# A change to a kernel

A Trainium2 kernel in Tile. Each change is traced through the code before it is run; then its result is given, and at the end why.

## The inputs

From the reference program:

~~~python
kernel_name = 'mk_recurrent_d2_jaxref_r8_4ca49e'
~~~

The reference program's inputs, by name, type and shape:

~~~text
L0_attn_x: float32 [2, 1024, 256]
L0_attn_W_Q: float32 [256, 256]
L0_attn_W_K: float32 [128, 256]
L0_attn_W_V: float32 [128, 256]
L0_attn_W_O: float32 [256, 256]
L0_ffn_lut: float32 [16]
L0_ffn_gate_idx: int32 [688, 256]
L0_ffn_up_idx: int32 [688, 256]
L0_ffn_down_idx: int32 [256, 688]
L1_attn_Wx: float32 [256, 256]
L1_attn_Ww: float32 [256, 256]
L1_attn_bw: float32 [256]
L1_attn_Wk: float32 [256, 256]
L1_attn_Wv: float32 [256, 256]
L1_attn_Wr: float32 [256, 256]
L1_attn_Wout: float32 [256, 256]
L1_attn_gamma: float32 [256]
L1_attn_beta: float32 [256]
L1_ffn_gate_w: float32 [8, 256]
L1_ffn_expert_gate: float32 [8, 176, 256]
L1_ffn_expert_up: float32 [8, 176, 256]
L1_ffn_expert_down: float32 [8, 256, 176]
L1_ffn_shared_gate: float32 [352, 256]
L1_ffn_shared_up: float32 [352, 256]
L1_ffn_shared_down: float32 [256, 352]
~~~

## The kernel

This version passes the check below. Parts that the changes do not touch are left out, as marked.

~~~python
import math
from contextlib import ExitStack
import numpy as np
import concourse.bass as bass
import concourse.tile as tile
from concourse import mybir
from concourse.bass import ts
from concourse._compat import with_exitstack
F32 = mybir.dt.float32
I32 = mybir.dt.int32
AF = mybir.ActivationFunctionType
ALU = mybir.AluOpType
AX = mybir.AxisListType
P = 128
B = 2
S = 1024
NT = B * S
NTC = NT // P
CPB = S // P
E = 256
KC = E // P
NBLK = NT // 512
BC = 512 // P
EPS = 1e-5
HD = 16
KV = 8
SLOT = 32
NQT = 4
HS = 24
INTER = 688
LUT = 16
F0 = [(i * P, min(P, INTER - i * P)) for i in range((INTER + P - 1) // P)]
NF0 = len(F0)
NLEV = 7
NE = 8
EI = 176
EXP_CH = NE * EI
SH_CH = 2 * EI
MOE_CH = EXP_CH + SH_CH
F1 = [(i * P, min(P, MOE_CH - i * P)) for i in range((MOE_CH + P - 1) // P)]
NF1 = len(F1)
NFE = EXP_CH // P
C_ID, C_SEL, C_LEV, C_ST = 0, P, 2 * P, 2 * P + 8 * P
C_PRIO = C_ST + P
C_ALL = C_PRIO + NE
@with_exitstack
def two_layer_kernel(
    ctx: ExitStack,
    tc: tile.TileContext,
    x_d,
    wqkv_d,
    wo_d,
    rope_d,
    lut_d,
    idx_d,
    w1_d,
    gb_d,
# ... lines 58 to 66 left out
):
    nc = tc.nc
    pers = ctx.enter_context(tc.tile_pool(name="pers", bufs=1))
    big = ctx.enter_context(tc.tile_pool(name="big", bufs=3, space=bass.MemoryType.PSUM))
    acc = ctx.enter_context(tc.tile_pool(name="acc", bufs=2, space=bass.MemoryType.PSUM))
    def bank2(name):
        return big.tile([P, 2, 512], F32, tag="big", name=name)
    def bank1(name):
        return acc.tile([P, 512], F32, tag="acc", name=name)
    xs = pers.tile([P, NTC, E], F32, name="xs")
    x_v = x_d.rearrange("(c p) e -> p c e", p=P)
    for n in range(NBLK):
        nc.sync.dma_start(xs[:, ts(n, BC), :], x_v[:, ts(n, BC), :])
    cst = pers.tile([P, C_ALL], F32, name="cst")
    nc.gpsimd.dma_start(cst, cst_d)
    ident = cst[:, C_ID : C_ID + P]
    densel = cst[:, C_SEL : C_SEL + P]
    levels = cst[:, C_LEV : C_LEV + 8 * P]
    after = cst[:, C_ST : C_ST + P]
    prio = cst[:, C_PRIO : C_PRIO + NE]
    epst = pers.tile([P, 1], F32, name="epst")
    nc.vector.memset(epst, EPS)
    onet = pers.tile([P, 1], F32, name="onet")
    nc.vector.memset(onet, 1.0)
    xnT = pers.tile([P, KC, NT], F32, name="xnT")
    s_sb = pers.tile([P, NTC, E], F32, name="s_sb")
    small = ctx.enter_context(tc.tile_pool(name="small", bufs=2))
    def row_stats(mv, src, name):
        st = small.tile([P, 6], F32, tag="bst", name=f"bst_{name}", bufs=4)
        nc.vector.bn_stats(st, src)
        nc.vector.bn_aggr(mv, st)
    def inv_std(mv, n, name):
        sd = small.tile([P, NTC], F32, tag="sd", name=f"sd_{name}")
        nc.scalar.activation(sd[:, :n], mv[:, :n, 1], AF.Sqrt, bias=epst)
        rstd = small.tile([P, NTC], F32, tag="rstd", name=f"rstd_{name}")
        nc.vector.reciprocal(rstd[:, :n], sd[:, :n])
        return rstd
    def norm_stats(rows, name):
        mv = small.tile([P, NTC, 2], F32, tag="mv", name=f"mv_{name}")
        for k, src in enumerate(rows):
            row_stats(mv[:, k, :], src, f"{name}_{k}")
        return mv, inv_std(mv, len(rows), name)
    def normalize(out, src, mv, rstd, k):
        nc.vector.tensor_scalar(
            out, src, mv[:, k, 0:1], rstd[:, k : k + 1], ALU.subtract, ALU.mult
        )
    def transpose_block(srcs, name):
        ps = bank2(name)
        for kc in range(KC):
            for k, s in enumerate(srcs):
                nc.tensor.transpose(ps[:, kc, ts(k, P)], s[:, ts(kc, P)], ident)
        return ps
    with tc.tile_pool(name="ffw", bufs=1) as ffw:
        wlut = ffw.tile([P, 2 * KC * INTER + NF0 * E], F32, name="wlut")
        wg0 = wlut[:, 0 : KC * INTER].rearrange("p (k f) -> p k f", k=KC)
        wu0 = wlut[:, KC * INTER : 2 * KC * INTER].rearrange("p (k f) -> p k f", k=KC)
        wd0 = wlut[:, 2 * KC * INTER :].rearrange("p (k f) -> p k f", k=NF0)
        with tc.tile_pool(name="att", bufs=1) as att, tc.tile_pool(
            name="att2", bufs=2
        ) as att2:
            wqkv = att.tile([P, KC, 512], F32, name="wqkv")
            nc.scalar.dma_start(wqkv, wqkv_d)
            rope = att.tile([P, 2, CPB, 8], F32, name="rope")
            nc.scalar.dma_start(rope, rope_d)
            lut = att.tile([P, LUT], F32, name="lut")
            nc.gpsimd.dma_start(lut, lut_d)
            wo = att.tile([P, NQT, E], F32, name="wo")
            nc.gpsimd.dma_start(wo, wo_d)
            for n in range(NBLK):
                tcs = list(range(n * BC, (n + 1) * BC))
                mv, rstd = norm_stats([xs[:, t, :] for t in tcs], f"a{n}")
                rows = []
                for k, t in enumerate(tcs):
                    xn = att2.tile([P, E], F32, tag="xn", name=f"xn0_{t}", bufs=4)
                    normalize(xn, xs[:, t, :], mv, rstd, k)
                    rows.append(xn)
                ps = transpose_block(rows, f"xnTp_{n}")
                nc.scalar.copy(xnT[:, :, ts(n, 512)], ps)
            LSTEP = wlut.shape[1] // 16
            codes = {}
            def decode(piece, j):
                at = slice(piece * LSTEP, (piece + 1) * LSTEP)
                if j == 0:
                    codes[piece] = att2.tile([P, LSTEP], I32, tag="idx", name=f"idx_{piece}")
                    nc.sync.dma_start(codes[piece], idx_d[:, at])
                dst = wlut[:, at]
                if j:
                    dst = att2.tile([P, LSTEP], F32, tag="pick", name=f"pick_{piece}_{j}")
                nc.vector.tensor_scalar(
                    dst, codes[piece], float(j), lut[:, j : j + 1], ALU.is_equal, ALU.mult
                )
                if j:
                    nc.gpsimd.tensor_tensor(wlut[:, at], wlut[:, at], dst, ALU.add)
            vpad = att.tile([P, NTC, KV, SLOT], F32, name="vpad")
            nc.gpsimd.memset(vpad, 0.0)
            nc.gpsimd.memset(vpad[:, :, :, HD : HD + 1], 1.0)
            knat = []
            for k in range(2):
                kn = att.tile([P, KV, SLOT], F32, name=f"knat{k}")
                nc.gpsimd.memset(kn, 0.0)
                nc.gpsimd.memset(kn[:, :, HD : HD + 1], -1.0)
                knat.append(kn)
            def prepare(b):
                qn = att2.tile([P, CPB, 2 * KV, SLOT], F32, tag="qn", name=f"qn_{b}")
                nc.gpsimd.memset(qn, 0.0)
                kT = att2.tile([P, 2, S], F32, tag="kT", name=f"kT_{b}")
                for c in range(CPB):
                    t = b * CPB + c
                    ps = bank1(f"qkv_{t}")
                    for kc in range(KC):
                        nc.tensor.matmul(
                            ps,
                            xnT[:, kc, ts(t, P)],
                            wqkv[:, kc, :],
                            start=(kc == 0),
                            stop=(kc == KC - 1),
                        )
                    nc.scalar.copy(
                        vpad[:, t, :, 0:HD],
                        ps[:, 384:512].rearrange("p (k d) -> p k d", d=HD),
                    )
                    qk = ps[:, 0:384].rearrange("p (h d) -> p h d", d=8)
                    cs = att2.tile([P, 2, HS, 8], F32, tag="cs", name=f"cs_{t}")
                    sn = att2.tile([P, 2, HS, 8], F32, tag="sn", name=f"sn_{t}")
                    for dst, which in ((cs, 0), (sn, 1)):
                        nc.vector.tensor_tensor(
                            dst.rearrange("p a h d -> p (a h) d"),
                            qk,
                            rope[:, which, c : c + 1, :].to_broadcast([P, 2 * HS, 8]),
                            ALU.mult,
                        )
                    kn = knat[c % 2]
                    for dst, hs in (
                        (qn[:, c, :, :], slice(0, 2 * KV)),
                        (kn, slice(2 * KV, HS)),
                    ):
                        nc.gpsimd.tensor_tensor(
                            dst[:, :, 0:8], cs[:, 0, hs, :], sn[:, 1, hs, :], ALU.subtract
                        )
                        nc.gpsimd.tensor_tensor(
                            dst[:, :, 8:16], cs[:, 1, hs, :], sn[:, 0, hs, :], ALU.add
                        )
                    pk = bank1(f"kTp_{t}")
                    for j in range(2):
                        nc.tensor.transpose(pk[:, ts(j, P)], kn[:, ts(j, 4), :], ident)
                    nc.scalar.copy(
                        kT[:, :, ts(c, P)], pk[:, 0:256].rearrange("p (j s) -> p j s", j=2)
                    )
                return qn, kT
            groups = [(b, T) for b in range(B) for T in range(NQT)]
            qns, kTs, ctxs = {}, {}, {}
            def turn_queries(g, tag):
                b, T = groups[g]
                ps = bank2(f"{tag}p_{g}")
                for c in range(CPB):
                    nc.tensor.transpose(
                        ps[:, c // 4, ts(c % 4, P)], qns[b][:, c, ts(T, 4), :], ident
                    )
                qT = att2.tile([P, 2, 512], F32, tag=tag, name=f"{tag}_{g}")
                nc.scalar.copy(qT, ps)
                return qT
            def find_max(g, qT, u):
                b, T = groups[g]
                c, i = divmod(u, 4)
                at = slice(SLOT * i, SLOT * (i + 1))
                ps = bank2(f"mx_{g}_{u}")
                for h in range(2):
                    nc.tensor.matmul(
                        ps[:, h, :],
                        qT[at, c // 4, ts(c % 4, P)],
                        kTs[b][at, T // 2, ts(h, 512)],
                        start=True,
                        stop=True,
                    )
                nc.vector.tensor_reduce(
                    qns[b][:, c, 4 * T + i, HD : HD + 1], ps, AX.XY, ALU.max
                )
            def weigh(g, qT, u):
                b, T = groups[g]
                h, c, pair = u // 16, (u // 2) % 8, u % 2
                ps = bank2(f"sc_{g}_{u}")
                for k in range(2):
                    i = 2 * pair + k
                    at = slice(SLOT * i, SLOT * (i + 1))
                    nc.tensor.matmul(
                        ps[:, k, :],
                        kTs[b][at, T // 2, ts(c, P)],
                        qT[at, h, :],
                        start=True,
                        stop=True,
                    )
                e = att2.tile([P, 2, 512], F32, tag="e", name=f"e_{g}_{u}")
                nc.scalar.activation(e, ps, AF.Exp, scale=1.0 / math.sqrt(E))
                return e
            def gather(g, u, e, cx):
                b, T = groups[g]
                c, pair = (u // 2) % 8, u % 2
                for k in range(2):
                    i = 2 * pair + k
                    nc.tensor.matmul(
                        cx[SLOT * i : SLOT * (i + 1), :],
                        vpad[:, b * CPB + c, 4 * (T // 2) + i, :],
                        e[:, k, :],
                        start=(c == 0),
                        stop=(c == CPB - 1),
                    )
            def finish(g, h, cx):
                b, T = groups[g]
                cs = att2.tile([P, 512], F32, tag="cxs", name=f"cxs_{g}_{h}", bufs=1)
                nc.vector.tensor_copy(cs, cx)
                pd = bank1(f"den_{g}_{h}")
                nc.tensor.matmul(pd, densel, cs, start=True, stop=True)
                rd = att2.tile([P, 512], F32, tag="rd", name=f"rd_{g}_{h}", bufs=1)
                nc.vector.reciprocal(rd, pd)
                nc.gpsimd.tensor_tensor(ctxs[b][:, T, ts(h, 512)], cs, rd, ALU.mult)
            def project(b):
                for c in range(CPB):
                    t = b * CPB + c
                    ps = bank1(f"so_{t}")
                    for T in range(NQT):
                        nc.tensor.matmul(
                            ps[:, 0:E],
                            ctxs[b][:, T, ts(c, P)],
                            wo[:, T, :],
                            start=(T == 0),
                            stop=(T == NQT - 1),
                        )
                    nc.scalar.copy(s_sb[:, t, :], ps[:, 0:E])
            qns[0], kTs[0] = prepare(0)
            before = turn_queries(0, "qTa")
            for u in range(32):
                find_max(0, before, u)
            qns[1], kTs[1] = prepare(1)
            for g in range(len(groups)):
                b, T = groups[g]
                if T == 0:
                    ctxs[b] = att.tile([P, NQT, S], F32, tag="ctx", name=f"ctx_{b}")
                qT = turn_queries(g, "qTb")
                ahead = g + 1 < len(groups)
                if ahead:
                    before = turn_queries(g + 1, "qTa")
                last = None
                cx = None
                for u in range(32):
                    e = weigh(g, qT, u)
                    if ahead:
                        find_max(g + 1, before, u)
                    if last is not None:
                        gather(g, u - 1, last, cx)
                        if u == 16:
                            finish(g, 0, cx)
                    if u % 16 == 0:
                        cx = bank1(f"cx_{g}_{u // 16}")
                    last = e
                    decode(2 * g + u // 16, u % 16)
                gather(g, 31, last, cx)
                finish(g, 1, cx)
                if T == NQT - 1:
                    project(b)
        with tc.tile_pool(name="ff0", bufs=2) as ff0:
            for n in range(NBLK):
                hT = ff0.tile([P, NF0, 512], F32, tag="hT", name=f"h0_{n}")
                for f, (lo, sz) in enumerate(F0):
                    ps = bank2(f"gu0_{n}_{f}")
                    for which, w in ((0, wg0), (1, wu0)):
                        for kc in range(KC):
                            nc.tensor.matmul(
                                ps[:sz, which, :],
                                w[:, kc, lo : lo + sz],
                                xnT[:, kc, ts(n, 512)],
                                start=(kc == 0),
                                stop=(kc == KC - 1),
                            )
                    sg = ff0.tile([P, 512], F32, tag="sg", name=f"sg0_{n}_{f}")
                    nc.scalar.activation(sg[:sz], ps[:sz, 0, :], AF.Silu)
                    nc.vector.tensor_tensor(hT[:sz, f, :], sg[:sz], ps[:sz, 1, :], ALU.mult)
                for k in range(BC):
                    t = n * BC + k
# ... lines 345 to 353 left out
                    g = ff0.tile([P, E], F32, tag="g", name=f"g0_{t}")
                    nc.scalar.activation(g, po[:, 0:E], AF.Silu)
                    sgt = ff0.tile([P, E], F32, tag="sgt", name=f"sgt0_{t}")
                    nc.gpsimd.tensor_tensor(sgt, s_sb[:, t, :], g, ALU.mult)
                    nc.gpsimd.tensor_tensor(xs[:, t, :], xs[:, t, :], sgt, ALU.add)
    moe = ctx.enter_context(tc.tile_pool(name="moe", bufs=1))
    wg1 = moe.tile([P, KC, MOE_CH], F32, name="wg1")
    wu1 = moe.tile([P, KC, MOE_CH], F32, name="wu1")
    esel = moe.tile([NE, EXP_CH], F32, name="esel")
    comb = moe.tile([P, NTC, NE], F32, name="comb")
    with tc.tile_pool(name="rec", bufs=1) as rec, tc.tile_pool(name="rec2", bufs=2) as rec2:
        gate = rec.tile([P, KC, NE], F32, name="gate")
        nc.sync.dma_start(gate, gate_d)
        gb = rec.tile([P, 2, KC], F32, name="gb")
        nc.sync.dma_start(gb, gb_d)
        w1 = rec.tile([P, KC, 6, E], F32, name="w1")
        nc.sync.dma_start(w1, w1_d)
        bw = rec.tile([P, E], F32, name="bw")
        nc.sync.dma_start(bw, bw_d)
        msk = rec.tile([P, NLEV, P], I32, name="msk")
# ... lines 374 to 377 left out
        def normed(t, name):
            xn = rec2.tile([P, E], F32, tag="xn", name=name, bufs=4)
            normalize(xn, xs[:, t, :], mva, ra, t)
            return xn
        mva, ra = norm_stats([xs[:, t, :] for t in range(NTC)], "b")
        mvb = small.tile([P, NTC, 2], F32, tag="mvb", name="mvb", bufs=1)
# ... lines 384 to 401 left out
        RS = [P, NTC, NE]
        def wide(ap):
            return ap.unsqueeze(2).to_broadcast(RS)
        def rt(name, shape=RS):
            return rec.tile(shape, F32, name=name)
# ... lines 407 to 416 left out
        tops, hots = [], []
# ... lines 418 to 437 left out
        def block(n):
            rows, tcs = [], list(range(n * BC, (n + 1) * BC))
            for t in tcs:
                xn = normed(t, f"xn1b_{t}")
                x2 = rec2.tile([P, E], F32, tag="x2", name=f"x2_{t}", bufs=4)
# ... lines 443 to 445 left out
            x2T = rec.tile([P, KC, 512], F32, tag="x2T", name=f"x2T_{n}")
            for kc in range(KC):
# ... lines 448 to 454 left out
                )
            def project_T(which, name):
                pp = bank2(name)
                for m in range(KC):
                    for kc in range(KC):
                        nc.tensor.matmul(
                            pp[:, m, :],
                            w1[:, kc, which, ts(m, P)],
                            x2T[:, kc, :],
                            start=(kc == 0),
                            stop=(kc == KC - 1),
                        )
                return pp
            wxT = rec.tile([P, KC, 512], F32, tag="tmp", name=f"wxT_{n}")
            nc.vector.tensor_copy(wxT, project_T(0, f"wxp_{n}"))
            rT = rec2.tile([P, KC, 512], F32, tag="rT", name=f"rT_{n}")
            nc.scalar.activation(rT, project_T(1, f"rp_{n}"), AF.Sigmoid)
            kT = rec2.tile([P, KC, 512], F32, tag="kT1", name=f"kT1_{n}")
            nc.vector.tensor_copy(kT, project_T(2, f"kp_{n}"))
            kv = rec2.tile([P, BC, 2 * E], F32, tag="kv", name=f"kv_{n}")
            z = rec2.tile([P, BC, E], F32, tag="z", name=f"z_{n}")
# ... lines 476 to 495 left out
            az = rec.tile([P, BC, E], F32, tag="tmp", name=f"az_{n}")
# ... lines 497 to 501 left out
        st, blocks = [], {}
        for b in range(B):
            s = rec.tile([P, 2, P], F32, name=f"state{b}")
            nc.gpsimd.memset(s, 0.0)
            st.append(s)
        for c in range(CPB):
            for b in range(B):
# ... lines 509 to 515 left out
                for m in range(2):
# ... lines 517 to 525 left out
                    d = rec2.tile([P, 8, P], F32, tag=f"dec{m}", name=f"d_{t}_{m}")
# ... lines 527 to 529 left out
                    k = rec2.tile([P, NLEV, P], F32, tag=f"kdec{m}", name=f"k_{t}_{m}")
# ... lines 531 to 536 left out
                    end = rec2.tile([P, 1], F32, tag=f"end{m}", name=f"end_{t}_{m}")
# ... lines 538 to 546 left out
                kend = rec2.tile([P, E], F32, tag="kend", name=f"ke_{t}")
                nc.scalar.activation(kend, pe[:, 0:E], AF.Exp, scale=-1.0)
                nc.gpsimd.tensor_tensor(kend, kend, kv[:, k4, 0:E], ALU.mult)
                w = rec2.tile([P, 2, 2, P], F32, tag="w", name=f"w_{t}")
# ... lines 551 to 595 left out
                yT = rec2.tile([P, 2, P], F32, tag="yT", name=f"yT_{t}")
# ... lines 597 to 623 left out
    with tc.tile_pool(name="ff1", bufs=2) as ff1:
        out_v = out_d.rearrange("(c p) e -> p c e", p=P)
        wd1 = ff1.tile([P, NF1, E], F32, name="wd1", bufs=1)
        nc.sync.dma_start(wd1, wd_d)
        for n in range(NBLK):
            combT = ff1.tile([NE, 512], F32, tag="combT", name=f"combT_{n}")
# ... lines 630 to 635 left out
            hT = ff1.tile([P, NF1, 512], F32, tag="hT1", name=f"h1_{n}")
            for f, (lo, sz) in enumerate(F1):
# ... lines 638 to 647 left out
                sg = ff1.tile([P, 512], F32, tag="sg1", name=f"sg1_{n}_{f}")
# ... lines 649 to 660 left out
            for k in range(BC):
# ... lines 662 to 671 left out
                g = ff1.tile([P, E], F32, tag="g1", name=f"g1_{t}")
                nc.scalar.activation(g, po[:, 0:E], AF.Silu)
                nc.gpsimd.tensor_tensor(g, s_sb[:, t, :], g, ALU.mult)
                o = ff1.tile([P, E], F32, tag="o", name=f"o_{t}")
                nc.gpsimd.tensor_tensor(o, xs[:, t, :], g, ALU.add)
                nc.sync.dma_start(out_v[:, t, :], o)
def _chunks(w, n):
    return np.ascontiguousarray(w.reshape((n, P) + w.shape[1:]).swapaxes(0, 1))
def _qkv_rows():
    q = np.empty((2, 2 * KV, 8), np.int64)
    k = np.empty((2, KV, 8), np.int64)
    for half in range(2):
# ... lines 684 to 692 left out
    return q, k, v
def _constants():
    f = np.float32
    pos = np.arange(S, dtype=f)
    freq = f(1.0) / np.power(f(10000.0), np.arange(0, 8, dtype=f) * f(2.0) / f(HD))
    ang = (pos[:, None] * freq[None, :]).astype(f)
    rope = np.stack([_chunks(np.cos(ang).astype(f), CPB), _chunks(np.sin(ang).astype(f), CPB)], 1)
# ... lines 700 to 715 left out
    cst[:, C_PRIO:] = np.arange(NE, 0, -1)
    esel = np.zeros((NE, EXP_CH), f)
    esel[np.arange(EXP_CH) // EI, np.arange(EXP_CH)] = 1.0
    return rope, cst, esel, msk
def _arrays(i):
    rq, rk, rv = _qkv_rows()
    wq, wk, wv = i["L0_attn_W_Q"], i["L0_attn_W_K"], i["L0_attn_W_V"]
    qk = np.concatenate([wq[rq], wk[rk]], axis=1).reshape(384, E)
    wqkv = np.concatenate([qk, wv[rv].reshape(P, E)], axis=0).T
    wo = np.zeros((P, NQT, E), np.float32)
    for T in range(NQT):
        for s in range(4):
            head = (4 * (T // 2) + s) * 2 + T % 2
            wo[SLOT * s : SLOT * s + HD, T, :] = i["L0_attn_W_O"][:, head * HD : (head + 1) * HD].T
    down = np.zeros((NF0 * P, E), i["L0_ffn_down_idx"].dtype)
    down[:INTER] = i["L0_ffn_down_idx"].T
    idx = np.concatenate(
        [
            _chunks(i["L0_ffn_gate_idx"].T, KC).reshape(P, -1),
            _chunks(i["L0_ffn_up_idx"].T, KC).reshape(P, -1),
            _chunks(down, NF0).reshape(P, -1),
        ],
        axis=1,
    )
    w1 = np.stack([i[f"L1_attn_{n}"] for n in ("Wx", "Wr", "Wk", "Wv", "Ww", "Wout")], axis=1)
    gb = np.stack([i["L1_attn_gamma"].reshape(KC, P).T, i["L1_attn_beta"].reshape(KC, P).T], 1)
    def rows(experts, shared):
        return np.concatenate([i[experts].reshape(EXP_CH, E), i[shared]], axis=0).T
    wd = np.zeros((NF1 * P, E), np.float32)
    wd[:EXP_CH] = i["L1_ffn_expert_down"].transpose(0, 2, 1).reshape(EXP_CH, E)
    wd[EXP_CH:MOE_CH] = i["L1_ffn_shared_down"].T
    rope, cst, esel, msk = _constants()
    arrays = {
        "x": i["L0_attn_x"].reshape(NT, E),
# ... lines 750 to 766 left out
def kernel(**inputs):
# ... lines 768 to 771 left out
    args = [
        nc.dram_tensor(n, a.shape, mybir.dt.from_np(a.dtype), kind="ExternalInput").ap()
        for n, a in arrays.items()
    ]
    out = nc.dram_tensor("out_x", (NT, E), F32, kind="ExternalOutput").ap()
# ... lines 777 to 781 left out
~~~

## The check

Each version is built for the chip and then run in the instruction-level simulator with its race detector on. The run must end, and the outputs must be finite and agree with the reference within bounds. A version can fail by a data race, a semaphore race, a deadlock, NaN or inf, wrong values, a read of memory that it has not written, or a refusal by the build. The simulator fills memory that was never written with NaN and refuses most reads of bytes that still belong to an earlier tile. Tile gives a tile its slot at its first write; tiles of one tag take their slots in the order in which the code first writes them, while other ready work may be reordered; a deadlock over slots is found when the kernel is built.

## Change 1, to the kernel above

~~~diff
--- before.py
+++ after.py
@@ -31,6 +31,7 @@
 LUT = 16
 F0 = [(i * P, min(P, INTER - i * P)) for i in range((INTER + P - 1) // P)]
 NF0 = len(F0)
+WLUT = 2 * KC * INTER + NF0 * E
 NLEV = 7
 NE = 8
 EI = 176
@@ -43,6 +44,307 @@
 C_ID, C_SEL, C_LEV, C_ST = 0, P, 2 * P, 2 * P + 8 * P
 C_PRIO = C_ST + P
 C_ALL = C_PRIO + NE
+def attention(nc, tc, xs, xnT, s_sb, wlut, ident, epst, wqkv_d, rope_d, lut_d, idx_d, wo_d):
+    with ExitStack() as st:
+        att = st.enter_context(tc.tile_pool(name="att", bufs=1))
+        att2 = st.enter_context(tc.tile_pool(name="att2", bufs=2))
+        psum = bass.MemoryType.PSUM
+        one = st.enter_context(tc.tile_pool(name="one", bufs=3, space=psum))
+        two = st.enter_context(tc.tile_pool(name="two", bufs=2, space=psum))
+        ctxp = st.enter_context(tc.tile_pool(name="ctxp", bufs=1, space=psum))
+        st.enter_context(tc.manual_schedule())
+        def bank(name):
+            return one.tile([P, 512], F32, tag="one", name=name)
+        wqkv = att.tile([P, KC, 512], F32, name="wqkv")
+        nc.scalar.dma_start(wqkv, wqkv_d)
+        rope = att.tile([P, 2, CPB, 8], F32, name="rope")
+        nc.scalar.dma_start(rope, rope_d)
+        lut = att.tile([P, LUT], F32, name="lut")
+        nc.gpsimd.dma_start(lut, lut_d)
+        wo = att.tile([P, KC, E], F32, name="wo")
+        nc.gpsimd.dma_start(wo, wo_d)
+        knat = []
+        for k in range(4):
+            kn = att.tile([P, KV, SLOT], F32, name=f"knat{k}")
+            nc.gpsimd.memset(kn, 0.0)
+            nc.gpsimd.memset(kn[:, :, HD : HD + 1], -1.0)
+            knat.append(kn)
+        qns, kTs = [], []
+        for b in range(B):
+            qns.append(att.tile([P, NQT, CPB, 4, SLOT], F32, name=f"qn{b}"))
+            kTs.append(att.tile([P, 2, S], F32, name=f"kT{b}"))
+        vpad = att.tile([P, NTC, KV, SLOT], F32, name="vpad")
+        nc.gpsimd.memset(qns[0], 0.0)
+        nc.gpsimd.memset(vpad[:, 0:CPB], 0.0)
+        nc.gpsimd.memset(vpad[:, 0:CPB, :, HD : HD + 1], 1.0)
+        nc.gpsimd.memset(qns[1], 0.0)
+        nc.gpsimd.memset(vpad[:, CPB:NTC], 0.0)
+        nc.gpsimd.memset(vpad[:, CPB:NTC, :, HD : HD + 1], 1.0)
+        mvs, rstds = [], []
+        def stats(b):
+            mv = att.tile([P, CPB, 2], F32, name=f"mv_a{b}")
+            for c in range(CPB):
+                bst = att2.tile([P, 6], F32, tag="bst", name=f"bst_a{b}_{c}", bufs=4)
+                nc.vector.bn_stats(bst, xs[:, b * CPB + c, :])
+                nc.vector.bn_aggr(mv[:, c, :], bst)
+            rstd = att.tile([P, CPB], F32, name=f"rstd_a{b}")
+            nc.scalar.activation(rstd, mv[:, :, 1], AF.Sqrt, bias=epst)
+            nc.vector.reciprocal(rstd, rstd)
+            mvs.append(mv)
+            rstds.append(rstd)
+        xns, rots = {}, {}
+        def norm(b, c):
+            t = b * CPB + c
+            xn = att2.tile([P, E], F32, tag="xn", name=f"xn0_{t}", bufs=4)
+            nc.vector.tensor_scalar(
+                xn, xs[:, t, :], mvs[b][:, c, 0:1], rstds[b][:, c : c + 1], ALU.subtract, ALU.mult
+            )
+            xns[t] = xn
+        def turn_x(b, c):
+            t = b * CPB + c
+            ps = bank(f"xnTp_{t}")
+            for kc in range(KC):
+                for k in range(2):
+                    nc.tensor.transpose(
+                        ps[:, (2 * kc + k) * P : (2 * kc + k + 1) * P], xns[t + k][:, ts(kc, P)], ident
+                    )
+            nc.scalar.copy(
+                xnT[:, :, t * P : (t + 2) * P], ps.rearrange("p (k s) -> p k s", k=KC)
+            )
+        def qkv(b, c):
+            t = b * CPB + c
+            ps = bank(f"qkv_{t}")
+            for kc in range(KC):
+                nc.tensor.matmul(
+                    ps, xnT[:, kc, ts(t, P)], wqkv[:, kc, :], start=(kc == 0), stop=(kc == KC - 1)
+                )
+            qk = ps[:, 0:384].rearrange("p (h d) -> p h d", d=8)
+            cs = att2.tile([P, 2, HS, 8], F32, tag="cs", name=f"cs_{t}", bufs=1)
+            sn = att2.tile([P, 2, HS, 8], F32, tag="sn", name=f"sn_{t}", bufs=1)
+            for dst, which in ((cs, 0), (sn, 1)):
+                nc.vector.tensor_tensor(
+                    dst.rearrange("p a h d -> p (a h) d"),
+                    qk,
+                    rope[:, which, c : c + 1, :].to_broadcast([P, 2 * HS, 8]),
+                    ALU.mult,
+                )
+            nc.scalar.copy(
+                vpad[:, t, :, 0:HD], ps[:, 384:512].rearrange("p (k d) -> p k d", d=HD)
+            )
+            kn = knat[c % 4]
+            for dst, hs in (
+                (kn, slice(2 * KV, HS)),
+                (qns[b][:, :, c], slice(0, 2 * KV)),
+            ):
+                def heads(a):
+                    return a if dst is kn else a.rearrange("p (t i) d -> p t i d", i=4)
+                nc.gpsimd.tensor_tensor(
+                    dst[..., 0:8], heads(cs[:, 0, hs, :]), heads(sn[:, 1, hs, :]), ALU.subtract
+                )
+                nc.gpsimd.tensor_tensor(
+                    dst[..., 8:16], heads(cs[:, 1, hs, :]), heads(sn[:, 0, hs, :]), ALU.add
+                )
+        def turn_k(b, c):
+            pk = bank(f"kTp_{b}_{c}")
+            pkv = pk.rearrange("p (j k s) -> p j k s", j=2, k=2)
+            for j in range(2):
+                for k in range(2):
+                    nc.tensor.transpose(
+                        pkv[:, j, k, :], knat[(c + k) % 4][:, ts(j, 4), :], ident
+                    )
+            nc.scalar.copy(
+                kTs[b][:, :, c * P : (c + 2) * P], pk.rearrange("p (j s) -> p j s", j=2)
+            )
+        LSTEP = WLUT // 8
+        codes = {}
+        def decode(piece, j):
+            at = slice(piece * LSTEP, (piece + 1) * LSTEP)
+            if j == 0:
+                codes[piece] = att2.tile([P, LSTEP], I32, tag="idx", name=f"idx_{piece}")
+                nc.sync.dma_start(codes[piece], idx_d[:, at])
+            dst = wlut[:, at]
+            if j:
+                dst = att2.tile([P, LSTEP], F32, tag="pick", name=f"pick_{piece}_{j}")
+            nc.vector.tensor_scalar(
+                dst, codes[piece], float(j), lut[:, j : j + 1], ALU.is_equal, ALU.mult
+            )
+            if j:
+                nc.gpsimd.tensor_tensor(wlut[:, at], wlut[:, at], dst, ALU.add)
+        GROUPS = B * NQT
+        UNITS = 16 * GROUPS
+        qTs, tops, es, cxs, cts, ctxs = {}, {}, {}, {}, {}, {}
+        def turn_q(g, h, tag):
+            b, T = divmod(g, NQT)
+            ps = bank(f"{tag}p_{g}_{h}")
+            for c in range(BC):
+                nc.tensor.transpose(ps[:, ts(c, P)], qns[b][:, T, BC * h + c], ident)
+            qT = att2.tile([P, 512], F32, tag=tag, name=f"{tag}_{g}_{h}")
+            nc.scalar.copy(qT, ps)
+            qTs[tag, g, h] = qT
+        def largest(n, pair):
+            g, u = divmod(n, 16)
+            b, T = divmod(g, NQT)
+            c, half = divmod(u, 2)
+            if half == 0 and pair == 0:
+                tops[g, c] = att2.tile([P, 2, 4], F32, tag="top", name=f"top_{g}_{c}", bufs=4)
+            ps = two.tile([P, 2, 512], F32, tag="two", name=f"mx_{n}_{pair}")
+            qT = qTs["qTa", g, c // BC]
+            for k in range(2):
+                i = 2 * pair + k
+                at = slice(SLOT * i, SLOT * (i + 1))
+                nc.tensor.matmul(
+                    ps[:, k, :],
+                    qT[at, ts(c % BC, P)],
+                    kTs[b][at, T // 2, ts(half, 512)],
+                    start=True,
+                    stop=True,
+                )
+            nc.vector.tensor_reduce(
+                tops[g, c][:, half, ts(pair, 2)], ps, AX.X, ALU.max
+            )
+            if half == 1 and pair == 1:
+                top = tops.pop((g, c))
+                nc.vector.tensor_tensor(
+                    qns[b][:, T, c, :, HD], top[:, 0, :], top[:, 1, :], ALU.max
+                )
+        def weigh(n, i):
+            g, u = divmod(n, 16)
+            b, T = divmod(g, NQT)
+            h, c = divmod(u, 8)
+            at = slice(SLOT * i, SLOT * (i + 1))
+            ps = bank(f"sc_{n}_{i}")
+            nc.tensor.matmul(
+                ps, kTs[b][at, T // 2, ts(c, P)], qTs["qTb", g, h][at, :], start=True, stop=True
+            )
+            e = att2.tile([P, 512], F32, tag="e", name=f"e_{n}_{i}", bufs=13)
+            nc.scalar.activation(e, ps, AF.Exp, scale=1.0 / math.sqrt(E))
+            es[n, i] = e
+        def gather(n):
+            if n < 0:
+                return
+            g, u = divmod(n, 16)
+            b, T = divmod(g, NQT)
+            h, c = divmod(u, 8)
+            if c == 0:
+                cxs[g, h] = ctxp.tile([P, 512], F32, tag="cx", name=f"cx_{g}_{h}")
+            for i in range(4):
+                nc.tensor.matmul(
+                    cxs[g, h][SLOT * i : SLOT * (i + 1), :],
+                    vpad[:, b * CPB + c, 4 * (T // 2) + i, :],
+                    es.pop((n, i)),
+                    start=(c == 0),
+                    stop=(c == CPB - 1),
+                )
+            if c == CPB - 1:
+                ct = att2.tile([P, 512], F32, tag="ct", name=f"ct_{g}_{h}", bufs=1)
+                nc.scalar.copy(ct, cxs.pop((g, h)))
+                cts[g, h] = ct
+        def divide(g, h):
+            b, T = divmod(g, NQT)
+            if b not in ctxs:
+                ctxs[b] = att.tile([P, CPB, E], F32, tag="ctx", name=f"ctx_{b}")
+            ps = bank(f"ctp_{g}_{h}")
+            ct = cts.pop((g, h))
+            for c in range(BC):
+                nc.tensor.transpose(ps[:, ts(c, P)], ct[:, ts(c, P)], ident)
+            psv = ps.rearrange("p (c i d) -> p c i d", c=BC, i=4)
+            rd = att2.tile([P, BC, 4, 1], F32, tag="rd", name=f"rd_{g}_{h}")
+            nc.vector.reciprocal(rd, psv[:, :, :, HD : HD + 1])
+            nc.vector.tensor_tensor(
+                ctxs[b][:, ts(h, BC), ts(T, 4 * HD)].rearrange("p c (i d) -> p c i d", i=4),
+                psv[:, :, :, 0:HD],
+                rd.to_broadcast([P, BC, 4, HD]),
+                ALU.mult,
+            )
+        def project(b, c):
+            t = b * CPB + c
+            ps = bank(f"cTp_{t}")
+            for kc in range(KC):
+                nc.tensor.transpose(ps[:, ts(kc, P)], ctxs[b][:, c, ts(kc, P)], ident)
+            cT = att2.tile([P, KC, P], F32, tag="cT", name=f"cT_{t}")
+            nc.scalar.copy(cT, ps[:, 0:E].rearrange("p (k s) -> p k s", k=KC))
+            po = bank(f"so_{t}")
+            for kc in range(KC):
+                nc.tensor.matmul(
+                    po[:, 0:E], cT[:, kc, :], wo[:, kc, :], start=(kc == 0), stop=(kc == KC - 1)
+                )
+            nc.scalar.copy(s_sb[:, t, :], po[:, 0:E])
+        AHEAD = 12
+        stats(0)
+        for c in range(0, CPB + 4, 2):
+            if c < CPB:
+                norm(0, c)
+                norm(0, c + 1)
+                turn_x(0, c)
+            if 2 <= c < CPB + 2:
+                qkv(0, c - 2)
+                qkv(0, c - 1)
+            if c >= 4:
+                turn_k(0, c - 4)
+        stats(1)
+        fill = []
+        for c in range(0, CPB, 2):
+            fill += [
+                lambda c=c: (norm(1, c), norm(1, c + 1)),
+                lambda c=c: turn_x(1, c),
+                lambda c=c: qkv(1, c),
+                lambda c=c: qkv(1, c + 1),
+                None,
+                lambda c=c: turn_k(1, c),
+            ]
+        decodes = [(piece, j) for piece in range(8) for j in range(LUT)]
+        turn_q(0, 0, "qTa")
+        turn_q(0, 1, "qTa")
+        for n in range(AHEAD):
+            largest(n, 0)
+            largest(n, 1)
+            if n == AHEAD - 2:
+                turn_q(0, 0, "qTb")
+        for n in range(0, UNITS + 2, 2):
+            on = n < UNITS
+            a, m = n, n + AHEAD
+            ahead = m < UNITS
+            def top(k, pair):
+                if ahead:
+                    largest(m + k, pair)
+            def wt(k, i):
+                if on:
+                    weigh(a + k, i)
+            wt(0, 3)
+            top(0, 0)
+            wt(1, 2)
+            wt(1, 3)
+            top(1, 0)
+            for _ in range(3 if n % 4 else 2):
+                if decodes and on:
+                    decode(*decodes.pop(0))
+            wt(0, 2)
+            wt(1, 0)
+            if (n + 2) % 8 == 0 and n + 2 < UNITS:
+                turn_q((n + 2) // 16, (n + 2) // 8 % 2, "qTb")
+            if (m + 2) % 8 == 0 and m + 2 < UNITS:
+                turn_q((m + 2) // 16, (m + 2) // 8 % 2, "qTa")
+            gather(a - 2)
+            wt(1, 1)
+            top(0, 1)
+            wt(0, 0)
+            top(1, 1)
+            wt(0, 1)
+            gather(a - 1)
+            if fill:
+                f = fill.pop(0)
+                if f:
+                    f()
+            done = a - 2
+            if done > 0 and done % 8 == 0:
+                g, h = divmod(done // 8 - 1, 2)
+                fill.insert(0, lambda g=g, h=h: divide(g, h))
+                if h == 1 and g % NQT == NQT - 1:
+                    fill += [lambda b=g // NQT, c=c: project(b, c) for c in range(CPB)]
+        divide(GROUPS - 1, 1) if cts else None
+        for f in fill:
+            if f:
+                f()
 @with_exitstack
 def two_layer_kernel(
     ctx: ExitStack,
@@ -67,8 +369,6 @@
 ):
     nc = tc.nc
     pers = ctx.enter_context(tc.tile_pool(name="pers", bufs=1))
-    big = ctx.enter_context(tc.tile_pool(name="big", bufs=3, space=bass.MemoryType.PSUM))
-    acc = ctx.enter_context(tc.tile_pool(name="acc", bufs=2, space=bass.MemoryType.PSUM))
     def bank2(name):
         return big.tile([P, 2, 512], F32, tag="big", name=name)
     def bank1(name):
@@ -117,212 +417,15 @@
                 nc.tensor.transpose(ps[:, kc, ts(k, P)], s[:, ts(kc, P)], ident)
         return ps
     with tc.tile_pool(name="ffw", bufs=1) as ffw:
-        wlut = ffw.tile([P, 2 * KC * INTER + NF0 * E], F32, name="wlut")
+        wlut = ffw.tile([P, WLUT], F32, name="wlut")
         wg0 = wlut[:, 0 : KC * INTER].rearrange("p (k f) -> p k f", k=KC)
         wu0 = wlut[:, KC * INTER : 2 * KC * INTER].rearrange("p (k f) -> p k f", k=KC)
         wd0 = wlut[:, 2 * KC * INTER :].rearrange("p (k f) -> p k f", k=NF0)
-        with tc.tile_pool(name="att", bufs=1) as att, tc.tile_pool(
-            name="att2", bufs=2
-        ) as att2:
-            wqkv = att.tile([P, KC, 512], F32, name="wqkv")
-            nc.scalar.dma_start(wqkv, wqkv_d)
-            rope = att.tile([P, 2, CPB, 8], F32, name="rope")
-            nc.scalar.dma_start(rope, rope_d)
-            lut = att.tile([P, LUT], F32, name="lut")
-            nc.gpsimd.dma_start(lut, lut_d)
-            wo = att.tile([P, NQT, E], F32, name="wo")
-            nc.gpsimd.dma_start(wo, wo_d)
-            for n in range(NBLK):
-                tcs = list(range(n * BC, (n + 1) * BC))
-                mv, rstd = norm_stats([xs[:, t, :] for t in tcs], f"a{n}")
-                rows = []
-                for k, t in enumerate(tcs):
-                    xn = att2.tile([P, E], F32, tag="xn", name=f"xn0_{t}", bufs=4)
-                    normalize(xn, xs[:, t, :], mv, rstd, k)
-                    rows.append(xn)
-                ps = transpose_block(rows, f"xnTp_{n}")
-                nc.scalar.copy(xnT[:, :, ts(n, 512)], ps)
-            LSTEP = wlut.shape[1] // 16
-            codes = {}
-            def decode(piece, j):
-                at = slice(piece * LSTEP, (piece + 1) * LSTEP)
-                if j == 0:
-                    codes[piece] = att2.tile([P, LSTEP], I32, tag="idx", name=f"idx_{piece}")
-                    nc.sync.dma_start(codes[piece], idx_d[:, at])
-                dst = wlut[:, at]
-                if j:
-                    dst = att2.tile([P, LSTEP], F32, tag="pick", name=f"pick_{piece}_{j}")
-                nc.vector.tensor_scalar(
-                    dst, codes[piece], float(j), lut[:, j : j + 1], ALU.is_equal, ALU.mult
-                )
-                if j:
-                    nc.gpsimd.tensor_tensor(wlut[:, at], wlut[:, at], dst, ALU.add)
-            vpad = att.tile([P, NTC, KV, SLOT], F32, name="vpad")
-            nc.gpsimd.memset(vpad, 0.0)
-            nc.gpsimd.memset(vpad[:, :, :, HD : HD + 1], 1.0)
-            knat = []
-            for k in range(2):
-                kn = att.tile([P, KV, SLOT], F32, name=f"knat{k}")
-                nc.gpsimd.memset(kn, 0.0)
-                nc.gpsimd.memset(kn[:, :, HD : HD + 1], -1.0)
-                knat.append(kn)
-            def prepare(b):
-                qn = att2.tile([P, CPB, 2 * KV, SLOT], F32, tag="qn", name=f"qn_{b}")
-                nc.gpsimd.memset(qn, 0.0)
-                kT = att2.tile([P, 2, S], F32, tag="kT", name=f"kT_{b}")
-                for c in range(CPB):
-                    t = b * CPB + c
-                    ps = bank1(f"qkv_{t}")
-                    for kc in range(KC):
-                        nc.tensor.matmul(
-                            ps,
-                            xnT[:, kc, ts(t, P)],
-                            wqkv[:, kc, :],
-                            start=(kc == 0),
-                            stop=(kc == KC - 1),
-                        )
-                    nc.scalar.copy(
-                        vpad[:, t, :, 0:HD],
-                        ps[:, 384:512].rearrange("p (k d) -> p k d", d=HD),
-                    )
-                    qk = ps[:, 0:384].rearrange("p (h d) -> p h d", d=8)
-                    cs = att2.tile([P, 2, HS, 8], F32, tag="cs", name=f"cs_{t}")
-                    sn = att2.tile([P, 2, HS, 8], F32, tag="sn", name=f"sn_{t}")
-                    for dst, which in ((cs, 0), (sn, 1)):
-                        nc.vector.tensor_tensor(
-                            dst.rearrange("p a h d -> p (a h) d"),
-                            qk,
-                            rope[:, which, c : c + 1, :].to_broadcast([P, 2 * HS, 8]),
-                            ALU.mult,
-                        )
-                    kn = knat[c % 2]
-                    for dst, hs in (
-                        (qn[:, c, :, :], slice(0, 2 * KV)),
-                        (kn, slice(2 * KV, HS)),
-                    ):
-                        nc.gpsimd.tensor_tensor(
-                            dst[:, :, 0:8], cs[:, 0, hs, :], sn[:, 1, hs, :], ALU.subtract
-                        )
-                        nc.gpsimd.tensor_tensor(
-                            dst[:, :, 8:16], cs[:, 1, hs, :], sn[:, 0, hs, :], ALU.add
-                        )
-                    pk = bank1(f"kTp_{t}")
-                    for j in range(2):
-                        nc.tensor.transpose(pk[:, ts(j, P)], kn[:, ts(j, 4), :], ident)
-                    nc.scalar.copy(
-                        kT[:, :, ts(c, P)], pk[:, 0:256].rearrange("p (j s) -> p j s", j=2)
-                    )
-                return qn, kT
-            groups = [(b, T) for b in range(B) for T in range(NQT)]
-            qns, kTs, ctxs = {}, {}, {}
-            def turn_queries(g, tag):
-                b, T = groups[g]
-                ps = bank2(f"{tag}p_{g}")
-                for c in range(CPB):
-                    nc.tensor.transpose(
-                        ps[:, c // 4, ts(c % 4, P)], qns[b][:, c, ts(T, 4), :], ident
-                    )
-                qT = att2.tile([P, 2, 512], F32, tag=tag, name=f"{tag}_{g}")
-                nc.scalar.copy(qT, ps)
-                return qT
-            def find_max(g, qT, u):
-                b, T = groups[g]
-                c, i = divmod(u, 4)
-                at = slice(SLOT * i, SLOT * (i + 1))
-                ps = bank2(f"mx_{g}_{u}")
-                for h in range(2):
-                    nc.tensor.matmul(
-                        ps[:, h, :],
-                        qT[at, c // 4, ts(c % 4, P)],
-                        kTs[b][at, T // 2, ts(h, 512)],
-                        start=True,
-                        stop=True,
-                    )
-                nc.vector.tensor_reduce(
-                    qns[b][:, c, 4 * T + i, HD : HD + 1], ps, AX.XY, ALU.max
-                )
-            def weigh(g, qT, u):
-                b, T = groups[g]
-                h, c, pair = u // 16, (u // 2) % 8, u % 2
-                ps = bank2(f"sc_{g}_{u}")
-                for k in range(2):
-                    i = 2 * pair + k
-                    at = slice(SLOT * i, SLOT * (i + 1))
-                    nc.tensor.matmul(
-                        ps[:, k, :],
-                        kTs[b][at, T // 2, ts(c, P)],
-                        qT[at, h, :],
-                        start=True,
-                        stop=True,
-                    )
-                e = att2.tile([P, 2, 512], F32, tag="e", name=f"e_{g}_{u}")
-                nc.scalar.activation(e, ps, AF.Exp, scale=1.0 / math.sqrt(E))
-                return e
-            def gather(g, u, e, cx):
-                b, T = groups[g]
-                c, pair = (u // 2) % 8, u % 2
-                for k in range(2):
-                    i = 2 * pair + k
-                    nc.tensor.matmul(
-                        cx[SLOT * i : SLOT * (i + 1), :],
-                        vpad[:, b * CPB + c, 4 * (T // 2) + i, :],
-                        e[:, k, :],
-                        start=(c == 0),
-                        stop=(c == CPB - 1),
-                    )
-            def finish(g, h, cx):
-                b, T = groups[g]
-                cs = att2.tile([P, 512], F32, tag="cxs", name=f"cxs_{g}_{h}", bufs=1)
-                nc.vector.tensor_copy(cs, cx)
-                pd = bank1(f"den_{g}_{h}")
-                nc.tensor.matmul(pd, densel, cs, start=True, stop=True)
-                rd = att2.tile([P, 512], F32, tag="rd", name=f"rd_{g}_{h}", bufs=1)
-                nc.vector.reciprocal(rd, pd)
-                nc.gpsimd.tensor_tensor(ctxs[b][:, T, ts(h, 512)], cs, rd, ALU.mult)
-            def project(b):
-                for c in range(CPB):
-                    t = b * CPB + c
-                    ps = bank1(f"so_{t}")
-                    for T in range(NQT):
-                        nc.tensor.matmul(
-                            ps[:, 0:E],
-                            ctxs[b][:, T, ts(c, P)],
-                            wo[:, T, :],
-                            start=(T == 0),
-                            stop=(T == NQT - 1),
-                        )
-                    nc.scalar.copy(s_sb[:, t, :], ps[:, 0:E])
-            qns[0], kTs[0] = prepare(0)
-            before = turn_queries(0, "qTa")
-            for u in range(32):
-                find_max(0, before, u)
-            qns[1], kTs[1] = prepare(1)
-            for g in range(len(groups)):
-                b, T = groups[g]
-                if T == 0:
-                    ctxs[b] = att.tile([P, NQT, S], F32, tag="ctx", name=f"ctx_{b}")
-                qT = turn_queries(g, "qTb")
-                ahead = g + 1 < len(groups)
-                if ahead:
-                    before = turn_queries(g + 1, "qTa")
-                last = None
-                cx = None
-                for u in range(32):
-                    e = weigh(g, qT, u)
-                    if ahead:
-                        find_max(g + 1, before, u)
-                    if last is not None:
-                        gather(g, u - 1, last, cx)
-                        if u == 16:
-                            finish(g, 0, cx)
-                    if u % 16 == 0:
-                        cx = bank1(f"cx_{g}_{u // 16}")
-                    last = e
-                    decode(2 * g + u // 16, u % 16)
-                gather(g, 31, last, cx)
-                finish(g, 1, cx)
-                if T == NQT - 1:
-                    project(b)
+        attention(
+            nc, tc, xs, xnT, s_sb, wlut, ident, epst, wqkv_d, rope_d, lut_d, idx_d, wo_d
+        )
+        big = ctx.enter_context(tc.tile_pool(name="big", bufs=3, space=bass.MemoryType.PSUM))
+        acc = ctx.enter_context(tc.tile_pool(name="acc", bufs=2, space=bass.MemoryType.PSUM))
         with tc.tile_pool(name="ff0", bufs=2) as ff0:
             for n in range(NBLK):
                 hT = ff0.tile([P, NF0, 512], F32, tag="hT", name=f"h0_{n}")
@@ -722,11 +825,10 @@
     wq, wk, wv = i["L0_attn_W_Q"], i["L0_attn_W_K"], i["L0_attn_W_V"]
     qk = np.concatenate([wq[rq], wk[rk]], axis=1).reshape(384, E)
     wqkv = np.concatenate([qk, wv[rv].reshape(P, E)], axis=0).T
-    wo = np.zeros((P, NQT, E), np.float32)
-    for T in range(NQT):
-        for s in range(4):
-            head = (4 * (T // 2) + s) * 2 + T % 2
-            wo[SLOT * s : SLOT * s + HD, T, :] = i["L0_attn_W_O"][:, head * HD : (head + 1) * HD].T
+    rows = [
+        ((4 * (T // 2) + s) * 2 + T % 2) * HD + d for T in range(NQT) for s in range(4) for d in range(HD)
+    ]
+    wo = _chunks(i["L0_attn_W_O"][:, rows].T, KC)
     down = np.zeros((NF0 * P, E), i["L0_ffn_down_idx"].dtype)
     down[:INTER] = i["L0_ffn_down_idx"].T
     idx = np.concatenate(
~~~

### Trace

1. The diff, in order.
   - `WLUT` is a new constant, 2*2*688 + 6*256 = 4288.
   - `attention` is new. It opens SBUF pools `att` and `att2`, and PSUM pools `one` (3 banks), `two` (2 tiles of 2 banks) and `ctxp` (1 bank), then enters `tc.manual_schedule()`.
   - Its tiles include `qns`, `kTs`, `vpad`, four `knat`, and tags `e` (13), `top` (4), `ct` (1), `ctx` (1), `cT`, `rd`, `qTa`, `qTb`, `idx`, `pick`.
   - Its loop walks 128 units in pairs, with maxima 12 units ahead and a list `fill` popped once per pair.
   - `big` and `acc` now open after `attention`.
   - `wlut` takes `WLUT`. The old attention is removed.
   - `wo` becomes `_chunks(...)`, [P, KC, E].

2. PSUM. 3 + 4 + 1 = 8 banks inside `attention`. The `ExitStack` closes them before `big` (6) and `acc` (2) open. `bank2` and `bank1` look up `big` and `acc` only when called, which is after those assignments. This closes.

3. SBUF, in bytes per partition.
   - `pers`: 16384*3 + 5664 + 64 = 54880. `small`, from its printed tags, is about 768. `wlut` is 17152.
   - `att`: 4096 + 512 + 64 + 2048 + 4096 + 32768 + 16384 + 16384 + 8192 + 192 = 84736.
   - `att2`: xn 4096, bst 128, cs and sn 3072, idx and pick 8576, qTa and qTb 8192, e 26624, ct 2048, rd 128, cT 2048, top 128 = 55040.
   - The sum is 212576 against about 208 KiB. It fits by a few hundred bytes on the printed lines.

4. Do the 13 slots of `e` suffice? At the start of a pair, units a-2 and a-1 hold 8. Five `wt` calls make 13, then `gather(a - 2)` frees 4. Three more `wt` calls make 12, and `gather(a - 1)` leaves 8. The peak is exactly 13, so slots taken as they fall free suffice.

5. Is `cx` safe with one bank? The four matmuls of a unit write quadrants 32i, each with `start=(c == 0)`. The Trainium skill's page on PSUM says the first-matmul clear covers the bank in only the quadrants written, so the four groups do not clear each other. At c = 7 `nc.scalar.copy(ct, ...)` reads it before the next `cx` is written. `ct` (bufs=1) is read by `divide` one pair later, well before the next c = 7. In `largest` and `weigh`, row tiles that follow each other have separate banks. No fault here.

6. Are queries turned at the right time? `turn_q(0, 0, "qTb")` follows units 0 to 10 of `largest`, and it needs 0 to 7. At n = 6, `turn_q(0, 1, "qTb")` needs 8 to 15, and maxima are issued through 17. `qTa` is turned while slot `HD` is still 0 from the memset, since `largest` for that half comes later. `top` [P, 2, 4] receives [P, 2] per reduce. These close.

7. Does the batch 1 preparation finish in time? `fill` has 24 items, with indices 6k to 6k+5 for c = 2k. One is popped per pair. At n = 10, 18, 26, 34, 42 and 50 a `divide` is inserted at the head, and it takes the next pop. Items 0 to 5 go at n = 0 to 10, 6 to 8 at 14 to 18, 9 to 11 at 22 to 26, 12 to 14 at 30 to 34, 15 to 17 at 38 to 42, 18 to 20 at 46 to 50, then 21 to 23 at 54 to 58. Item 23 is `turn_k(1, 6)`, the only writer of `kTs[1]` columns 768 to 1023, at n = 58.
   Unit 65 is issued at n = 52 (m = 64, k = 1): g = 4, c = 0, half = 1. It reads `kTs[b][at, T // 2, ts(half, 512)]`, columns 512 to 1023. No memset covers `kTs`. So columns 768 to 1023 are read before their writer is issued. In code order the later write can only wait for this read. This is a fault of type G, if a run is reached.

8. Does `ctx`, with one slot, survive the change of batch? `ctxs[b] = att.tile([P, CPB, E], F32, tag="ctx", ...)` sits in pool `att`, bufs=1. At n = 66, done = 64 gives (g, h) = (3, 1): `divide(3, 1)` goes to the head and eight `project(0, c)` are appended. The `fill` list was otherwise empty by then. Pops: n = 68 `divide(3, 1)`, 70, 72 and 74 `project(0, 0)` to `project(0, 2)`. At n = 74, done = 72 gives (4, 0), and `fill.insert(0, ...)` places `divide(4, 0)` ahead of `project(0, 3)` to `project(0, 7)`.
   At n = 76 `divide(4, 0)` finds b = 1 absent, makes `ctx_1`, and writes it with `nc.vector.tensor_tensor`. That first write needs the only slot of `ctx`. `ctx_0` is still to be read by the transposes in `project(0, 3)` onward, popped at n = 78, 80, 82, 86 and 88.

9. Can those transposes overtake the blocked write? `st.enter_context(tc.manual_schedule())` indicates that the written order is kept. VectorE is then stopped at the `ctx_1` write. Before PE reaches `project(0, 3)` at the end of n = 78 come four `largest` calls of that pair, each needing a `two` tile. A `two` slot is freed only by `tensor_reduce` on VectorE behind the blocked write, and there are two slots. PE stops, `project(0, 7)` is never reached, and `ctx_0` is never released. The wait is a cycle. Only free reordering could avoid it, and the schedule context points against that.

10. The other moved pieces. `wo` rows are 64T + 16s + d, matching `ts(T, 4 * HD)` and 16i in `divide`. `decode` has 8 pieces of 536 columns; its 128 steps at 2 or 3 per pair end within the 64 pairs. `vpad` and `qns` are memset before use. GpSimd operands are all in SBUF. No further fault.

11. Weighing. Two faults stand. The `kTs[1]` read at n = 52 would show only in a run. The `ctx` slot cycle at n = 76 is met while the kernel is built, since slot deadlocks are found there, so it ranks first. The forecast is a deadlock over the single `ctx` slot; if reordering let the build through, the unwritten keys would fail the run.

Verdict before the run: it deadlocks (chance of passing: 3 in 100).

### Result

The version deadlocked.

~~~text
DeadlockException: Deadlock detected!
Tile ctx_1_3429 (needed by I-3437, InstTensorTensor from kernel.py::253) is waiting for a slot of tag 'ctx' of pool 'att' (bufs=1); all of that tag's slots are held by ctx_0_985.
Tile mx_90_1_3491 (needed by I-3492, InstMatmult from kernel.py::195) is waiting for a slot of tag 'two' of pool 'two' (bufs=2); all of that tag's slots are held by mx_90_0_3443, mx_91_0_3455.
If the tiles on a line above must be live at the same time, raise bufs= for their tag or give some of them another tag.
  line 879, in kernel: with tile.TileContext(nc) as tc:
~~~

## Trying a fix

Steps 8 and 9 found this: `ctx_1_3429` is the `divide(4, 0)` write of n = 76, `ctx_0_985` awaits `project(0, 3)` onward, and `mx_90_1_3491` is n = 78. Step 7's late keys are mended too, as are batch 1's projections, which n = 130 alone would append.

~~~diff
--- before.py
+++ after.py
@@ -290,5 +290,4 @@
                 lambda c=c: qkv(1, c),
                 lambda c=c: qkv(1, c + 1),
-                None,
                 lambda c=c: turn_k(1, c),
             ]
@@ -341,6 +340,10 @@
                 fill.insert(0, lambda g=g, h=h: divide(g, h))
                 if h == 1 and g % NQT == NQT - 1:
-                    fill += [lambda b=g // NQT, c=c: project(b, c) for c in range(CPB)]
+                    fill += [
+                        lambda b=g // NQT, c=c: [project(b, k) for k in range(c, min(c + 3, CPB))]
+                        for c in range(0, CPB, 3)
+                    ]
         divide(GROUPS - 1, 1) if cts else None
+        fill += [lambda c=c: project(B - 1, c) for c in range(CPB)]
         for f in fill:
             if f:
~~~

Projections now go at n = 70, 72 and 74, before `divide(4, 0)` at 76, so one `ctx` slot suffices and `ct` is freed before n = 80. Without `None`, `turn_k(1, 6)` comes at n = 48, before the reads at 52. The tail writes batch 1 of `s_sb`. No storage is added. The close SBUF total and values never yet run remain risks, but every printed tag's earlier uses precede its reuse. Chance of passing: 82 in 100.

The patched version passed the check.

The run confirms that the three edits together build and give right values in the simulator; the patched version was not run on a chip. None was tested alone, so the `None` and tail edits rest on the recount. The patch cures the order of writing. It gives up the spare pop before each `turn_k(1, c)` and the spread of one projection per pop. A separate list for projections would serve if it placed all eight before `divide(4, 0)` at n = 76; one pop per pair from n = 68 would not.

## Why change 1 failed

The deciding rule comes from the message and the stated slot rule: a tile gets its slot at its first write, so with `bufs=1` every read of the earlier tile must be able to finish before that write, without needing anything queued behind it. Before the change `ctx` was single too, but all of `project(b)` was written before the next `ctx`.

The second fault follows from a plainer rule: a read written before its writer gets no dependency on it, since the later write can only wait for the read. The keys of batch 1 therefore have to be written before the maxima that read them.

The third is a loop bound. The last pair is n = 128, where done = 126, so the branch for (g, h) = (7, 1) never runs. Without the added line, `s_sb` for t = 8 to 15 stays unwritten when the feed-forward reads it.

On a chip. The build stops while the instructions are being ordered, so no program exists and nothing reaches a chip.

The trace in hindsight. The forecast was right, and steps 8 and 9 decided it.

Step 5 is false in "read by `divide` one pair later": `ct` for unit 7 is copied at n = 8, the insertion comes at n = 10 and the pop at n = 12, two pairs later.

The second fault, step 7, recounts correctly. It was never seen in a run of its own, as the build stopped first. The patched version lacks it: with the four `None` items gone, `fill` holds 20 items for batch 1, and the last goes at n = 48.

"No further fault" in step 10 and "Two faults stand" in step 11 are false: no `project(1, c)` ever enters `fill`, and the closing lines wrote only `divide(GROUPS - 1, 1)`. The patched version appends the eight projections of batch 1 after it.

Step 9 took `manual_schedule` to keep the written order; the message fits that. The patched version changes no pool or tile and was built, which settles the space doubt of step 3.

To carry over. When deferred work shares one queue and new items go to its head, list which item first writes a tile that reuses a slot, and check that every reader of the slot's earlier tile is written before it or can run without anything queued behind that write. Recount, too, the deadlines of items that the insertions push back, and check that the loop's last pass still triggers the last items.
